# A change to a kernel

A Trainium2 kernel in raw Bass. Each change is traced through the code before it is run; then its result is given, and at the end why.

## The inputs

From the reference program:

~~~python
kernel_name = 'mk_adaln_d1_jaxref_r8_9651f8'
~~~

The reference program's inputs, by name, type and shape:

~~~text
L0_attn_x: float32 [16, 256, 128]
L0_attn_Wq: float32 [128, 128]
L0_attn_bq: float32 [128]
L0_attn_Wk: float32 [128, 128]
L0_attn_bk: float32 [128]
L0_attn_Wv: float32 [128, 128]
L0_attn_bv: float32 [128]
L0_attn_Wo: float32 [128, 128]
L0_attn_bo: float32 [128]
L0_attn_W1: float32 [128, 512]
L0_attn_b1: float32 [512]
L0_attn_W2: float32 [512, 128]
L0_attn_b2: float32 [128]
L0_attn_g1: float32 [128]
L0_attn_beta1: float32 [128]
L0_attn_g2: float32 [128]
L0_attn_beta2: float32 [128]
L0_ffn_W_r: float32 [128, 128]
L0_ffn_W_k: float32 [128, 128]
L0_ffn_W_v: float32 [128, 128]
L0_ffn_mu_r: float32 [128]
L0_ffn_mu_k: float32 [128]
L0_c: float32 [16, 128]
L0_wmod: float32 [128, 768]
~~~

## The kernel

This version passes the check below. Parts that the changes do not touch are left out, as marked.

~~~python
from contextlib import ExitStack
import numpy as np
import concourse.bass as bass
from concourse import mybir
F32 = mybir.dt.float32
BF16 = mybir.dt.bfloat16
ALU = mybir.AluOpType
ACT = mybir.ActivationFunctionType
S, L, D = 16, 256, 128
NC = L // 128
H, DH = 16, 8
FF = 4
# ... lines 13 to 22 stand in the diff
            return ctx.enter_context(nc.sbuf_tensor(name, shape, dt))
        def sem(name):
            return ctx.enter_context(nc.semaphore(name))
        banks = [ctx.enter_context(nc.psum_tensor(f"bank{i}", [128, 512], F32)) for i in range(8)]
        kqvo = sb("kqvo", [128, 4, D])
        wk, wq, wv, wo = (kqvo[:, i, :] for i in range(4))
        w12 = sb("w12", [128, 2, FF * 128])
        w1, w2 = w12[:, 0, :], w12[:, 1, :].rearrange("p (f d) -> p f d", f=FF)
        mix_w = sb("mix_w", [128, 3, D])
        wrT, wkT, wvT = (mix_w[:, i, :] for i in range(3))
        cols = sb("cols", [128, COLS])
        wmod = sb("wmod", [128, 6 * D])
        ident = sb("ident", [128, 128])
        ones = sb("ones", [128, 1])
        headmask = sb("headmask", [128, H, DH])
        power = sb("power", [128, NC])
# ... lines 39 to 41 left out
        b1_cols = sb("b1_cols", [128, FF])
        beta1_b2 = sb("beta1_b2", [128, 1])
# ... lines 44 to 48 left out
        modT = sb("modT", [128, KINDS, S])
# ... lines 50 to 57 left out
        part_mask = sb("part_mask", [3, 2])
        high = [sb(f"high{i}", [3, D], BF16) for i in range(2)]
# ... lines 60 to 67 stand in the diff
        k_sb = sb("k_sb", [128, NC, D])
# ... lines 69 to 74 left out
        ksum = a_sb[:, D:D + 1]
        kv_raw = sb("kv_raw", [128, D])
# ... lines 77 to 81 left out
        ny = sb("ny", [128, NC, D])
        x1T = sb("x1T", [128, L])
        hid = sb("hid", [128, FF, L])
        z1 = sb("z1", [128, NC, D])
        xb = sb("xb", [128, NC, D])
        x2 = [sb(f"x2_{p}", [128, NC, D]) for p in range(2)]
        n3 = sb("n3", [128, NC, D])
        keepT = sb("keepT", [128, 2, L])
        mixT = sb("mixT", [128, 2, L])
# ... lines 91 to 99 stand in the diff
        vare = {n: sb(f"vare_{n}", [128, NC]) for n in NORMS}
        rstd = {n: sb(f"rstd_{n}", [128, NC]) for n in NORMS}
        x_in = [sem(f"x_in{i}") for i in range(3)]
        cols_loaded, kq_loaded = sem("cols_loaded"), sem("kq_loaded")
# ... lines 104 to 111 stand in the diff
        warm_ok, gates_turned, rows_ok = sem("warm_ok"), sem("gates_turned"), sem("rows_ok")
        cols_mm, bv_mm, bias_mm, b1_mm = map(sem, ("cols_mm", "bv_mm", "bias_mm", "b1_mm"))
        bq_ok, b1_ok = sem("bq_ok"), sem("b1_ok")
        parts, cols_ok, bv_ok = sem("parts"), sem("cols_ok"), sem("bv_ok")
        gate_ok, shift_cols = sem("gate_ok"), sem("shift_cols")
# ... lines 117 to 119 left out
        (hT_ok, x1T_ok, expk_ok, expq_ok, attT_ok, hida_ok, hidb_ok, keep_ok, a_ok, tanh_ok, reluk_ok, ksq_ok) = map(
            sem, ("hT_ok x1T_ok expk_ok expq_ok attT_ok hida_ok hidb_ok keep_ok a_ok tanh_ok reluk_ok "
                 "ksq_ok").split())
        (n1_ok, ny_ok, n3_ok, k_ok, q_ok, wvm_ok, kvr_ok, den_ok, rden_ok, att_ok, z1_ok, x2_ok, mix_ok,
         prod_ok) = map(sem, ("n1_ok ny_ok n3_ok k_ok q_ok wvm_ok kvr_ok den_ok rden_ok att_ok z1_ok x2_ok mix_ok "
# ... lines 125 to 131 stand in the diff
        x_dram = a["x"].rearrange("s (c p) d -> p (s c) d", p=128)
        out_dram = out.rearrange("s (c p) d -> s p c d", p=128)
# ... lines 134 to 145 stand in the diff
            count = min(count, most)
            if count > 0:
                eng.wait_ge(signal, count)
        block = ctx.enter_context(nc.Block())
        @block.sync
        def _(sp):
            sp.dma_start(x_all[:, 0:NC, :], x_dram[:, 0:NC, :]).then_inc(x_in[0], 16)
            sp.dma_start(wmod[:, 0:2 * D], a["wmod"][:, 0:2 * D]).then_inc(wmod_loaded[0], 16)
            sp.dma_start(kqvo[:, 0:2, :], a["kqvo"][:, 0:2, :]).then_inc(kq_loaded, 16)
            sp.dma_start(kqvo[:, 2:4, :], a["kqvo"][:, 2:4, :]).then_inc(wvo_loaded, 16)
            sp.dma_start(x_all[:, NC:4 * NC, :], x_dram[:, NC:4 * NC, :]).then_inc(x_in[1], 16)
            sp.dma_start(wmod[:, 2 * D:], a["wmod"][:, 2 * D:]).then_inc(wmod_loaded[1], 16)
# ... lines 158 to 198 stand in the diff
            act.dma_start(cols[:, :], a["cols"]).then_inc(cols_loaded, 16)
            act.wait_ge(const_dve, 2)
            nc.scalar.activation(table_load[:, :], neg1[:, :], ACT.Tanh)
            act.dma_start(bias3[:, :], a["bk"].rearrange("(a d) -> a d", a=1).broadcast_to([3, D])).then_inc(bias_loaded, 16)
            act.wait_ge(cols_loaded, 16)
            nc.scalar.activation(tanh_c[:, :], cols[:, 0:S], ACT.Tanh, scale=0.5).then_inc(tanh_c_ok, 1)
            act.dma_start(mix_w[:, :, :], a["mix_w"]).then_inc(mix_loaded, 16)
# ... lines 206 to 211 stand in the diff
                    need(act, y_mm, sa - 1)
                    need(act, hT_mm, sa + 1)
                    nc.scalar.activation(hT[t % 2][:, :], banks[0][:, 0:L], ACT.Identity, scale=mod_col(CA, sa),
                                         bias=mod_col(SABO, sa)).then_inc(hT_ok, 1)
                if live(t - 2):
                    need(act, x1T_mm, sd + 1)
                    nc.scalar.activation(x1T[:, :], banks[7][:, 0:L], ACT.Identity, scale=cols[:, G1:G1 + 1],
                                         bias=beta1_b2[:, :]).then_inc(x1T_ok, 1)
                if live(t - 4):
                    need(act, mix_ok, sc)
# ... lines 222 to 232 stand in the diff
                    if t == 0:
# ... lines 234 to 260 left out
                if live(t - 4):
# ... lines 262 to 267 left out
                    nc.scalar.activation(tanh_r[:, :, :], chunked(banks[4]), ACT.Tanh, scale=0.5).then_inc(tanh_ok, 1)
                if t == 1:
                    act.wait_ge(gates_turned, 1)
# ... lines 271 to 278 stand in the diff
            nc.gpsimd.memset(headmask[:, :, :], 1.0).then_inc(const_pool, 1)
# ... lines 280 to 289 left out
            def norm_scale(name, count):
                need(pool, mv_ok[name], count)
                nc.gpsimd.tensor_tensor(vare[name][:, :], mv[name][:, :, 1], eps[:, :], ALU.add).then_inc(vare_ok[name], 1)
# ... lines 293 to 308 stand in the diff
                    nc.gpsimd.tensor_tensor(k_pair[:, :], k_sb[:, 0, :], k_sb[:, 1, :], ALU.add).then_inc(pair_ok, 1)
                y_first = t == S
                if y_first:
                    norm_scale("ny", sb_ + 1)
                if live(t - 3):
                    norm_scale("n3", sp_ + 1)
                if live(t):
                    need(pool, a_ok, sa + 1)
                    nc.gpsimd.tensor_tensor(kvs[:, D:D + H], headmask[:, :, 0], ksum.broadcast_to([128, H]),
                                            ALU.mult).then_inc(s16_ok, 1)
                if live(t - 1) and not y_first:
                    norm_scale("ny", sb_ + 1)
                if live(t):
                    need(pool, kvr_ok, sa + 1)
                    nc.gpsimd.tensor_tensor(kvs[:, 0:D], kv_raw[:, :], headmask[:, :, :].rearrange("p h d -> p (h d)"),
# ... lines 324 to 341 stand in the diff
            nc.vector.memset(ones[:, :], 1.0).then_inc(const_dve, 1)
            nc.vector.memset(neg1[:, :], -1.0).then_inc(const_dve, 1)
            nc.vector.memset(ones3[:, :], 0.0).then_inc(const_dve, 1)
            nc.vector.memset(eps[:, :], EPS_LN).then_inc(const_dve, 1)
# ... lines 346 to 349 left out
            def norm_stats(name, source):
                for c in range(NC):
                    ins = nc.vector.bn_stats(stats[name][:, c, :], source(c))
                ins.then_inc(stats_ok[name], 1)
            def norm_mv(name, count=None):
                if count is not None:
                    dve.wait_ge(const_dve, 1)
                    need(dve, stats_ok[name], count)
                for c in range(NC):
                    ins = nc.vector.bn_aggr(mv[name][:, c, :], stats[name][:, c, :])
                ins.then_inc(mv_ok[name], 1)
# ... lines 361 to 419 left out
            def shift_columns():
                dve.wait_ge(cols_ok, 2)
                for i in range(2):
                    mu = cols[:, MU + i:MU + i + 1]
                    nc.vector.tensor_scalar(modT[:, FIRST + i, :], modT[:, SB, :], mu, None, ALU.mult)
                    last = nc.vector.tensor_scalar(modT[:, MOVE + i, :], modT[:, CB, :], mu, None, ALU.mult)
                last.then_inc(shift_cols, 1)
                dve.wait_ge(shift_cols, 1)
                nc.vector.tensor_tensor(modT[:, KEEP:KEEP + 2, :], modT[:, CB:CB + 1, :].broadcast_to([128, 2, S]),
                                        modT[:, MOVE:MOVE + 2, :], ALU.subtract).then_inc(shift_cols, 1)
            def take_n3(t):
# ... lines 431 to 463 stand in the diff
                y = chunked(banks[1])
                z = chunked(banks[6])
                x2_p = x2[(t - 3) % 2]
                step_end(t - 1)
                def q_elu():
# ... lines 469 to 478 stand in the diff
                        last = nc.vector.tensor_tensor(att[:, c, :].rearrange("p (h d) -> p h d", h=H),
                                                       u[:, c, 0:D].rearrange("p (h d) -> p h d", h=H),
                                                       rden[:, c, :].unsqueeze(2).broadcast_to([128, H, DH]), ALU.mult)
                    last.then_inc(att_ok, 1)
# ... lines 483 to 499 left out
                if live(t - 1):
                    need(dve, den_ok, sb_ + 1)
# ... lines 502 to 516 stand in the diff
                    need(dve, expk_ok, sa + 1)
# ... lines 518 to 530 stand in the diff
                    norm_stats("n3", lambda c: x2_p[:, c, :])
                    if y_first:
                        norm_mv("ny", sb_ + 1)
                if t == 1:
# ... lines 535 to 548 stand in the diff
                    next_n1()
# ... lines 550 to 553 left out
                if live(t - 1) and not y_first:
                    norm_mv("ny", sb_ + 1)
                if t == 1:
# ... lines 557 to 569 stand in the diff
                if t == 1:
                    dve.wait_ge(b1_mm, 1)
# ... lines 572 to 578 stand in the diff
            def keep_warm(count):
                for _ in range(count):
                    nc.tensor.matmul(banks[7][:, 0:128], warm[:, :], warm[:, :], start=True, stop=True)
# ... lines 582 to 613 left out
            def transpose_in(bank, tile, signal):
                for c in range(NC):
                    last = nc.tensor.transpose(bank[:, c * 128:(c + 1) * 128], tile[:, c, :], ident[:, :])
                last.then_inc(signal, 1)
# ... lines 618 to 620 left out
            def feed_forward_out(f0, f1):
                for f in range(f0, f1):
                    for c in range(NC):
                        last = nc.tensor.matmul(banks[6][:, c * D:(c + 1) * D], hid[:, f, c * 128:(c + 1) * 128], w2[:, f, :],
                                                start=False, stop=(f == FF - 1 and c == NC - 1))
                return last
            def n3_transposes(t):
                sc = t - 4
                need(pe, n3_ok, sc + 1)
                need(pe, mix_ok, sc)
                transpose_in(banks[2], n3, h2T_mm)
            def mix_products(t):
                sc = t - 4
                if live(t - 4):
                    if sc == 0:
                        pe.wait_ge(mix_loaded, 16)
                    need(pe, attT_ok, sc + 4)
                    need(pe, mixk_ok, sc + 1)
                    nc.tensor.matmul(banks[0][:, 0:L], wkT, mixT[:, 1, :], start=True, stop=True).then_inc(kk_mm, 1)
                    need(pe, mix_ok, sc + 1)
                    need(pe, k_ok, sc + 5)
                    for c in range(NC):
                        last = nc.tensor.matmul(banks[4][:, c * D:(c + 1) * D], mixT[:, 0, c * 128:(c + 1) * 128], wrT,
                                                start=True, stop=True)
                    last.then_inc(r_mm, 1)
            def step(t):
# ... lines 647 to 667 left out
                if live(t - 2):
                    need(pe, ny_ok, sd + 1)
                    need(pe, hida_ok, sd)
                    transpose_in(banks[7], ny, x1T_mm)
# ... lines 672 to 683 stand in the diff
                    need(pe, q_ok, sb_ + 1)
                    need(pe, ny_ok, sb_)
                    for c in range(NC):
                        last = nc.tensor.matmul(banks[1][:, c * (D + H):(c + 1) * (D + H)], qT[:, c * 128:(c + 1) * 128],
# ... lines 688 to 736 left out
                if live(t):
                    need(pe, pair_ok, sa + 1)
                    nc.tensor.matmul(banks[3][:, D:D + 1], k_pair[:, :], ones[:, :], start=True, stop=True).then_inc(aks_mm, 1)
                    if t == 0:
                        keep_warm(2)
                if t == 1:
# ... lines 743 to 749 stand in the diff
                        need(pe, hida_ok, sd + 1)
# ... lines 751 to 754 left out
                if live(t):
                    need(pe, a_ok, sa + 1)
                    need(pe, wvm_ok, sa + 1)
# ... lines 758 to 781 stand in the diff
    nc = bacc.Bacc("TRN2", target_bir_lowering=False, num_devices=1)
# ... lines 783 to 804 left out
    scratch = {"bv": nc.dram_tensor("bv_rows_dram", (S, D), F32, kind="Internal").ap(),
               "rows": nc.dram_tensor("mod_rows_dram", (S, 3, D), F32, kind="Internal").ap()}
# ... lines 807 to 809 left out
~~~

## The check

Each version is built for the chip and then run in the instruction-level simulator with its race detector on. The run must end, and the outputs must be finite and agree with the reference within bounds. A version can fail by a data race, a semaphore race, a deadlock, NaN or inf, wrong values, a read of memory that it has not written, or a refusal by the build. The simulator fills memory that was never written with NaN and refuses most reads of bytes that still belong to an earlier tile. The race detector takes semaphore waits and drains, with what follows from them, as order. Queue order serves between TensorE's matmuls and transposes, except in the row-tile case below; on another engine it does not order a compute instruction's write after an earlier compute instruction's read, whatever the distance. It also counts as data races, when nothing orders them, two engines on one PSUM bank and 32-partition quadrant, reads included; two matmuls from different row tiles of one tiling mode into one bank and quadrant; and two Pool instructions in which different Q7 cores both read or both write the same 16 partitions, the cores being counted from each operand's start partition. A wait on an engine's compute instruction covers its earlier compute instructions. Most reads of SBUF or PSUM bytes last written under another tensor's name are refused, padding included.

## Change 1, to the kernel above

~~~diff
--- before.py
+++ after.py
@@ -13,10 +13,14 @@
 EPS_ATTN = 1e-6
 EPS_LN = 1e-5
 WARM = 8
-STEPS_DEEP = 4
+MIX_AT = 8
 G1, BETA1, MU, B1, BQ, B2, G2, BETA2, BO, COLS = (S + i for i in (0, 1, 2, 4, 8, 9, 10, 11, 12, 15))
 CA, CB, SA, SB, MOVE, KEEP, FIRST, SABO, KINDS = 0, 1, 2, 3, 4, 6, 8, 10, 11
 G_ROW, GB_ROW, GATE_ROW = range(3)
+R_W, K_W = range(2)
+BV_PARTS = ((0, 2), (2, 8), (8, 16))
+GM_PARTS = ((0, 2), (2, 6), (6, 11), (11, 16))
+LAST = S - 1
 def build(nc, a, out, scratch):
     with ExitStack() as ctx:
         def sb(name, shape, dt=F32):
@@ -60,8 +64,8 @@
         rest = sb("rest", [3, D])
         bias_parts = sb("bias_parts", [128, D], BF16)
         x_all = sb("x_all", [128, S * NC, D])
-        bv_row = [sb(f"bv_row{p}", [128, D]) for p in range(2)]
-        gm_rows = [sb(f"gm_rows{p}", [128, 3, D]) for p in range(2)]
+        bv_row = sb("bv_row", [128, S, D])
+        gm_rows = sb("gm_rows", [128, S, 3, D])
         n1 = [sb(f"n1_{p}", [128, NC, D]) for p in range(2)]
         hT = [sb(f"hT{p}", [128, L]) for p in range(2)]
         exp_k = sb("exp_k", [128, NC, D])
@@ -91,9 +95,16 @@
         tanh_r = sb("tanh_r", [128, NC, D])
         relu_k = sb("relu_k", [128, L])
         ksqT = sb("ksqT", [128, L])
-        wv_gate = sb("wv_gate", [128, D])
+        wv_gate = [sb(f"wv_gate{p}", [128, D]) for p in range(4)]
         prod = sb("prod", [128, NC, D])
-        out_sb = sb("out_sb", [128, NC, D])
+        out_sb = [sb(f"out_sb{p}", [128, NC, D]) for p in range(2)]
+        xb_last = sb("xb_last", [128, NC, D])
+        mix_now = sb("mix_now", [128, 2, D])
+        mix_prev = sb("mix_prev", [128, 2, D])
+        h2 = [sb(f"h2_{p}", [128, 1 + L]) for p in range(2)]
+        shift_n3 = sb("shift_n3", [128, NC])
+        relu_last, ksq_last = sb("relu_last", [128, L]), sb("ksq_last", [128, L])
+        tanh_last, prod_last, out_last = (sb(n, [128, NC, D]) for n in ("tanh_last", "prod_last", "out_last"))
         NORMS = ("n1", "ny", "z", "n3")
         stats = {n: sb(f"stats_{n}", [128, NC, 6]) for n in NORMS}
         mv = {n: sb(f"mv_{n}", [128, NC, 2]) for n in NORMS}
@@ -104,8 +115,8 @@
         wmod_loaded = [sem(f"wmod_loaded{i}") for i in range(2)]
         wvo_loaded, w12_loaded, mix_loaded = map(sem, ("wvo_loaded", "w12_loaded", "mix_loaded"))
         bv_loaded, bias_loaded, bv_stored, rows_stored = map(sem, ("bv_loaded", "bias_loaded", "bv_stored", "rows_stored"))
-        bv_in = [sem(f"bv_in{p}") for p in range(2)]
-        gm_in = [sem(f"gm_in{p}") for p in range(2)]
+        bv_in = [sem(f"bv_in{i}") for i in range(len(BV_PARTS))]
+        gm_in = [sem(f"gm_in{i}") for i in range(len(GM_PARTS))]
         stored = sem("stored")
         const_pool, const_dve = sem("const_pool"), sem("const_dve")
         tanh_c_ok, silu_ok = sem("tanh_c_ok"), sem("silu_ok")
@@ -125,7 +136,12 @@
                               "prod_ok").split())
         stats_ok = {n: sem(f"stats_ok_{n}") for n in NORMS}
         mv_ok = {n: sem(f"mv_ok_{n}") for n in NORMS}
-        mixk_ok, last_ok = sem("mixk_ok"), sem("last_ok")
+        mixk_ok, keepk_ok = sem("mixk_ok"), sem("keepk_ok")
+        hid_last, vare_last, shift_ok, mixw_ok = map(sem, ("hid_last", "vare_last", "shift_ok", "mixw_ok"))
+        x2_last, n3_last, z_last, h2T_last, kk_last, r_last, v_last, h2_ok, relu_last_ok, ksq_last_ok, tanh_last_ok, \
+            prod_last_ok, out_last_ok = ([sem(f"{n}{c}") for c in range(NC)] for n in (
+                "x2_last n3_last z_last h2T_last kk_last r_last v_last h2_ok relu_last_ok ksq_last_ok tanh_last_ok "
+                "prod_last_ok out_last_ok").split())
         s16_ok, kv_ok, xb_ok, wvg_ok, out_ok, pair_ok = map(sem, "s16_ok kv_ok xb_ok wvg_ok out_ok pair_ok".split())
         vare_ok = {n: sem(f"vare_ok_{n}") for n in NORMS}
         rstd_ok = {n: sem(f"rstd_ok_{n}") for n in NORMS}
@@ -134,12 +150,16 @@
         def chunked(bank):
             return bank[:, 0:NC * D].rearrange("p (c d) -> p c d", c=NC)
         def steps(step):
-            for t in range(S + STEPS_DEEP):
+            for t in range(S + 1):
                 step(t)
         def live(s):
             return 0 <= s < S
         def draining(t):
             return t >= S
+        def part_of(parts, s):
+            return next(i for i, (first, end) in enumerate(parts) if first <= s < end)
+        def gate_tile(s):
+            return wv_gate[s % 4]
         def hidden_bank(t):
             return banks[3] if draining(t) else banks[6]
         def need(eng, signal, count, most=S):
@@ -158,41 +178,30 @@
             sp.wait_ge(bv_ok, 1)
             sp.dma_start(scratch["bv"], bv_rows[:, :]).then_inc(bv_stored, 16)
             sp.wait_ge(bv_stored, 16)
-            def load_bv(t):
-                if not live(t):
-                    return
-                s, p = t, t % 2
-                need(sp, kvr_ok, s - 1)
-                sp.dma_start(bv_row[p][:, :], scratch["bv"][s:s + 1, :].broadcast_to([128, D])).then_inc(bv_in[p], 16)
-            def load_gm(t):
-                if not live(t):
-                    return
-                s, p = t, t % 2
-                need(sp, wvg_ok, s - 1)
-                sp.dma_start(gm_rows[p][:, :, :],
-                             scratch["rows"][s:s + 1, :, :].broadcast_to([128, 3, D])).then_inc(gm_in[p], 16)
-            def store(t):
-                if not live(t):
-                    return
-                s = t
-                need(sp, out_ok, s + 1)
-                if s == S - 1:
-                    sp.dma_start(out_dram[s, :, 0, :], out_sb[:, 0, :]).then_inc(stored, 16)
-                else:
-                    sp.dma_start(out_dram[s:s + 1, :, :, :].squeeze(0), out_sb[:, :, :]).then_inc(stored, 16)
+            def load_bv(i):
+                first, end = BV_PARTS[i]
+                sp.dma_start(bv_row[:, first:end, :],
+                             scratch["bv"][first:end, :].unsqueeze(0).broadcast_to([128, end - first, D])).then_inc(bv_in[i], 16)
+            def load_gm(i):
+                first, end = GM_PARTS[i]
+                sp.dma_start(gm_rows[:, first:end, :, :],
+                             scratch["rows"][first:end, :, :].unsqueeze(0).broadcast_to([128, end - first, 3, D])).then_inc(
+                                 gm_in[i], 16)
             load_bv(0)
+            sp.dma_start(w12[:, :, :], a["w12"]).then_inc(w12_loaded, 16)
             load_bv(1)
-            sp.dma_start(w12[:, :, :], a["w12"]).then_inc(w12_loaded, 16)
             sp.dma_start(x_all[:, 4 * NC:, :], x_dram[:, 4 * NC:, :]).then_inc(x_in[2], 16)
+            load_bv(2)
             sp.wait_ge(rows_ok, 1)
             sp.dma_start(scratch["rows"], mod_rows[:, :, :]).then_inc(rows_stored, 16)
             sp.wait_ge(rows_stored, 16)
-            def step(t):
-                if t > 0:
-                    load_bv(t + 1)
-                load_gm(t - 2)
-                store(t - 4)
-            steps(step)
+            for i in range(len(GM_PARTS)):
+                load_gm(i)
+            for s in range(LAST):
+                sp.wait_ge(out_ok, s + 1)
+                sp.dma_start(out_dram[s, :, :, :], out_sb[s % 2][:, :, :]).then_inc(stored, 16)
+            sp.wait_ge(out_last_ok[0], 1)
+            sp.dma_start(out_dram[LAST, :, 0, :], out_last[:, 0, :]).then_inc(stored, 16)
             sp.wait_ge(stored, 16 * (S + 1))
         @block.scalar
         def _(act):
@@ -206,6 +215,11 @@
             act.wait_ge(cols_ok, 1)
             def mod_col(kind, s):
                 return modT[:, kind, s:s + 1]
+            def keep_first(s):
+                nc.scalar.activation(keepT[:, :, 0:1], modT[:, FIRST:FIRST + 2, s:s + 1], ACT.Copy)
+            def keep(i, s):
+                nc.scalar.activation(keepT[:, i, 1:L], banks[2][:, 0:L - 1], ACT.Identity, scale=mod_col(KEEP + i, s),
+                                     bias=mod_col(SB, s)).then_inc((keep_ok, keepk_ok)[i], 1)
             def step(t):
                 sa, sb_, sd, sc = t, t - 1, t - 2, t - 4
                 if live(t):
@@ -222,11 +236,9 @@
                     need(act, h2T_mm, sc + 1)
                     if sc == 0:
                         act.wait_ge(shift_cols, 2)
-                    nc.scalar.activation(keepT[:, :, 0:1], modT[:, FIRST:FIRST + 2, sc:sc + 1], ACT.Copy)
-                    for i in range(2):
-                        last = nc.scalar.activation(keepT[:, i, 1:L], banks[2][:, 0:L - 1], ACT.Identity,
-                                                    scale=mod_col(KEEP + i, sc), bias=mod_col(SB, sc))
-                    last.then_inc(keep_ok, 1)
+                    keep_first(sc)
+                    keep(K_W, sc)
+                    keep(R_W, sc)
                 if live(t):
                     need(act, k_mm, sa + 1)
                     nc.scalar.activation(exp_k[:, :, :], chunked(banks[4]), ACT.Exp, bias=neg1[:, :]).then_inc(expk_ok, 1)
@@ -271,8 +283,65 @@
                     nc.scalar.activation(mod_rows[:, :, :], banks[2][0:S, D:4 * D].rearrange("p (k d) -> p k d", k=3),
                                          ACT.Copy).then_inc(rows_ok, 1)
             steps(step)
-            act.wait_ge(last_ok, 2)
-            act.dma_start(out_dram[S - 1, :, 1, :], out_sb[:, 1, :]).then_inc(stored, 16)
+            def squared_relu(bank, relu, square, part, relu_signal, signal, count):
+                nc.scalar.activation(relu[:, part], bank[:, part], ACT.Relu).then_inc(relu_signal, 1)
+                act.wait_ge(relu_signal, count)
+                nc.scalar.activation(square[:, part], relu[:, part], ACT.Square).then_inc(signal, 1)
+            s13, s14 = LAST - 2, LAST - 1
+            whole, c0, c1 = slice(0, L), slice(0, 128), slice(128, L)
+            act.wait_ge(mix_ok, s13)
+            keep_first(s13)
+            act.wait_ge(x1T_mm, S)
+            nc.scalar.activation(x1T[:, :], banks[7][:, 0:L], ACT.Identity, scale=cols[:, G1:G1 + 1],
+                                 bias=beta1_b2[:, :]).then_inc(x1T_ok, 1)
+            act.wait_ge(h2T_mm, s13 + 1)
+            keep(K_W, s13)
+            act.wait_ge(w1a_mm, S)
+            for f in range(FF):
+                if f == 2:
+                    act.wait_ge(w1b_mm, S)
+                bank = banks[3] if f >= 2 else banks[7]
+                nc.scalar.activation(hid[:, f, :], bank[:, f % 2 * L:(f % 2 + 1) * L], ACT.Relu,
+                                     bias=b1_cols[:, f:f + 1]).then_inc(hid_last, 1)
+            keep(R_W, s13)
+            act.wait_ge(shift_ok, 1)
+            for c in range(NC):
+                last = nc.scalar.activation(n3[:, c, :], x2[s14 % 2][:, c, :], ACT.Identity, scale=rstd["n3"][:, c:c + 1],
+                                            bias=shift_n3[:, c:c + 1])
+            last.then_inc(n3_ok, 1)
+            act.wait_ge(kk_mm, s13 + 1)
+            squared_relu(banks[0], relu_k, ksqT, whole, reluk_ok, ksq_ok, s13 + 1)
+            act.wait_ge(h2T_mm, s14 + 1)
+            nc.scalar.activation(h2[0][:, 1:1 + L], banks[2][:, 0:L], ACT.Identity, scale=mod_col(CB, s14),
+                                 bias=mod_col(SB, s14)).then_inc(h2_ok[0], 1)
+            act.wait_ge(r_mm, s13 + 1)
+            act.wait_ge(prod_ok, s13)
+            nc.scalar.activation(tanh_r[:, :, :], chunked(banks[4]), ACT.Tanh, scale=0.5).then_inc(tanh_ok, 1)
+            def h2_of_last(c):
+                act.wait_ge(h2T_last[c], 1)
+                nc.scalar.activation(h2[1][:, 1 + c * 128:1 + (c + 1) * 128], banks[(7, 3)[c]][:, 0:128], ACT.Identity,
+                                     scale=mod_col(CB, LAST), bias=mod_col(SB, LAST)).then_inc(h2_ok[1], 1)
+            def squared_relu_of_last(c):
+                act.wait_ge(kk_last[c], 1)
+                squared_relu(banks[(0, 2)[c]], relu_last, ksq_last, (c0, c1)[c], relu_last_ok[c], ksq_last_ok[c], 1)
+            def tanh_of_last(c):
+                act.wait_ge(r_last[c], 1)
+                nc.scalar.activation(tanh_last[:, c, :], banks[(4, 1)[c]][:, c * D:(c + 1) * D], ACT.Tanh,
+                                     scale=0.5).then_inc(tanh_last_ok[c], 1)
+            h2_of_last(0)
+            act.wait_ge(kk_mm, s14 + 1)
+            act.wait_ge(v_mm, s13 + 1)
+            squared_relu(banks[0], relu_k, ksqT, whole, reluk_ok, ksq_ok, s14 + 1)
+            h2_of_last(1)
+            act.wait_ge(r_mm, s14 + 1)
+            act.wait_ge(prod_ok, s14)
+            nc.scalar.activation(tanh_r[:, :, :], chunked(banks[4]), ACT.Tanh, scale=0.5).then_inc(tanh_ok, 1)
+            squared_relu_of_last(0)
+            tanh_of_last(0)
+            squared_relu_of_last(1)
+            tanh_of_last(1)
+            act.wait_ge(out_last_ok[1], 1)
+            act.dma_start(out_dram[LAST, :, 1, :], out_last[:, 1, :]).then_inc(stored, 16)
         @block.gpsimd
         def _(pool):
             nc.gpsimd.memset(ident[:, :], 0.0).then_inc(const_pool, 1)
@@ -293,16 +362,31 @@
                 need(pool, vare_ok[name], count)
                 nc.gpsimd.tensor_tensor(rstd[name][:, :], vare[name][:, :], power[:, :], ALU.pow).then_inc(rstd_ok[name], 1)
             norm_scale("n1", 1)
+            def gate_weights(s):
+                need(pool, v_mm, s - 3)
+                pool.wait_ge(gm_in[part_of(GM_PARTS, s)], 16)
+                nc.gpsimd.tensor_tensor(gate_tile(s)[:, :], wvT, gm_rows[:, s, GATE_ROW, :], ALU.mult).then_inc(wvg_ok, 1)
+            def x_plus_shift(s, tile):
+                pool.wait_ge(gm_in[part_of(GM_PARTS, s)], 16)
+                nc.gpsimd.tensor_tensor(tile[:, :, :], x_all[:, NC * s:NC * (s + 1), :],
+                                        gm_rows[:, s, GB_ROW:GB_ROW + 1, :].broadcast_to([128, NC, D]),
+                                        ALU.add).then_inc(xb_ok, 1)
+            def take_out(s):
+                need(pool, stored, 16 * (s - 1))
+                need(pool, prod_ok, s + 1)
+                nc.gpsimd.tensor_tensor(out_sb[s % 2][:, :, :], x2[s % 2][:, :, :], prod[:, :, :], ALU.add).then_inc(out_ok, 1)
             def step(t):
                 sa, sb_, sd, sp_, sc = t, t - 1, t - 2, t - 3, t - 4
                 if live(t + 1):
                     norm_scale("n1", sa + 2)
                 if live(t - 4):
-                    need(pool, v_mm, sc)
                     if sc == 0:
                         pool.wait_ge(mix_loaded, 16)
-                    nc.gpsimd.tensor_tensor(wv_gate[:, :], wvT, gm_rows[t % 2][:, GATE_ROW, :],
-                                            ALU.mult).then_inc(wvg_ok, 1)
+                    gate_weights(sc)
+                if t == S:
+                    x_plus_shift(LAST, xb_last)
+                    for s in range(LAST - 2, S):
+                        gate_weights(s)
                 if live(t):
                     need(pool, aks_mm, sa)
                     need(pool, k_ok, sa + 1)
@@ -324,18 +408,35 @@
                                             ALU.mult).then_inc(kv_ok, 1)
                 if live(t - 2):
                     need(pool, x2_ok, sd)
-                    need(pool, gm_in[t % 2], 16 * (sd // 2 + 1), 16 * S)
-                    nc.gpsimd.tensor_tensor(xb[:, :, :], x_all[:, NC * sd:NC * (sd + 1), :],
-                                            gm_rows[t % 2][:, GB_ROW:GB_ROW + 1, :].broadcast_to([128, NC, D]),
-                                            ALU.add).then_inc(xb_ok, 1)
-                    norm_scale("z", sd + 1)
+                    x_plus_shift(sd, xb)
+                    if t < S:
+                        norm_scale("z", sd + 1)
+                    else:
+                        tail_scale("z", slice(0, NC), 1)
                 if live(t - 4):
-                    need(pool, stored, 16 * sc, 16 * S)
-                    need(pool, prod_ok, sc + 1)
-                    part = slice(0, 1) if sc == S - 1 else slice(0, NC)
-                    nc.gpsimd.tensor_tensor(out_sb[:, part, :], x2[t % 2][:, part, :], prod[:, part, :],
-                                            ALU.add).then_inc(out_ok, 1)
+                    take_out(sc)
+                if t == MIX_AT:
+                    nc.gpsimd.tensor_tensor(mix_now[:, :, :], mix_w[:, 0:2, :],
+                                            cols[:, MU:MU + 2].unsqueeze(2).broadcast_to([128, 2, D]),
+                                            ALU.mult).then_inc(mixw_ok, 1)
+                    pool.wait_ge(mixw_ok, 1)
+                    nc.gpsimd.tensor_tensor(mix_prev[:, :, :], mix_w[:, 0:2, :], mix_now[:, :, :],
+                                            ALU.subtract).then_inc(mixw_ok, 1)
+                    for i in range(2):
+                        nc.gpsimd.memset(h2[i][:, 0:1], 0.0).then_inc(mixw_ok, 1)
+            def tail_scale(name, part, count):
+                pool.wait_ge(vare_last, count)
+                nc.gpsimd.tensor_tensor(rstd[name][:, part], vare[name][:, part], power[:, part],
+                                        ALU.pow).then_inc(rstd_ok[name], 1)
             steps(step)
+            first, second = slice(0, 1), slice(1, 2)
+            tail_scale("n3", slice(0, NC), 2)
+            tail_scale("z", first, 3)
+            tail_scale("z", second, 4)
+            tail_scale("n3", first, 5)
+            tail_scale("n3", second, 6)
+            take_out(LAST - 2)
+            take_out(LAST - 1)
         @block.vector
         def _(dve):
             nc.vector.memset(warm[:, :], 1.0).then_inc(warm_ok, 1)
@@ -431,33 +532,43 @@
                 sp_ = t - 3
                 need(dve, h2T_mm, sp_)
                 normalise("n3", n3, lambda c: x2[(t - 3) % 2][:, c, :], sp_ + 1, n3_ok)
+            def centred(s):
+                z = chunked(banks[6])
+                need(dve, mv_ok["z"], s + 1)
+                dve.wait_ge(gm_in[part_of(GM_PARTS, s)], 16)
+                for c in range(NC):
+                    last = nc.vector.scalar_tensor_tensor(z1[:, c, :], z[:, c, :], mv["z"][:, c, 0:1],
+                                                          gm_rows[:, s, G_ROW, :], ALU.subtract, ALU.mult)
+                last.then_inc(z1_ok, 1)
+            def middle(s):
+                need(dve, xb_ok, s + 1)
+                need(dve, out_ok, s - 1)
+                need(dve, z1_ok, s + 1)
+                need(dve, rstd_ok["z"], s + 1)
+                for c in range(NC):
+                    last = nc.vector.scalar_tensor_tensor(x2[s % 2][:, c, :], z1[:, c, :], rstd["z"][:, c:c + 1],
+                                                          xb[:, c, :], ALU.mult, ALU.add)
+                last.then_inc(x2_ok, 1)
             def step_end(t):
                 sd, sc = t - 2, t - 4
                 z = chunked(banks[6])
                 if live(t - 2):
                     need(dve, z_mm, sd + 1)
                     norm_stats("z", lambda c: z[:, c, :])
-                z_first = t == S + 1
-                if z_first:
+                if live(t - 4):
+                    gated(sc)
+                if live(t - 2):
                     norm_mv("z", sd + 1)
-                    take_n3(t)
-                if live(t - 4):
-                    need(dve, tanh_ok, sc + 1)
-                    need(dve, v_mm, sc + 1)
-                    if sc == S - 1:
-                        dve.wait_ge(out_ok, S - 1)
-                        dve.wait_ge(stored, 16 * (S - 1))
-                        for c, signal in enumerate((prod_ok, last_ok)):
-                            nc.vector.scalar_tensor_tensor(prod[:, c, :], tanh_r[:, c, :], 1.0, banks[5][:, c * D:(c + 1) * D],
-                                                           ALU.add, ALU.mult).then_inc(signal, 1)
-                        dve.wait_ge(last_ok, 1)
-                        nc.vector.tensor_tensor(out_sb[:, 1, :], x2[(S - 1) % 2][:, 1, :], prod[:, 1, :],
-                                                ALU.add).then_inc(last_ok, 1)
-                    else:
-                        nc.vector.scalar_tensor_tensor(prod[:, :, :], tanh_r[:, :, :], 1.0, chunked(banks[5]), ALU.add,
-                                                       ALU.mult).then_inc(prod_ok, 1)
-                if live(t - 2) and not z_first:
-                    norm_mv("z", sd + 1)
+            def gated(s):
+                need(dve, tanh_ok, s + 1)
+                need(dve, v_mm, s + 1)
+                need(dve, out_ok, s)
+                nc.vector.scalar_tensor_tensor(prod[:, :, :], tanh_r[:, :, :], 1.0, chunked(banks[5]), ALU.add,
+                                               ALU.mult).then_inc(prod_ok, 1)
+            def mix_half(i, s):
+                need(dve, (keep_ok, keepk_ok)[i], s + 1)
+                nc.vector.scalar_tensor_tensor(mixT[:, i, :], banks[2][:, 0:L], modT[:, MOVE + i, s:s + 1],
+                                               keepT[:, i, :], ALU.mult, ALU.add).then_inc((mix_ok, mixk_ok)[i], 1)
             def step(t):
                 sa, sb_, sd, sp_, sc = t, t - 1, t - 2, t - 3, t - 4
                 u = banks[1][:, 0:NC * (D + H)].rearrange("p (c e) -> p c e", c=NC)
@@ -469,10 +580,6 @@
                     need(dve, expq_ok, sa + 1)
                     nc.vector.scalar_tensor_tensor(qT[:, :], exp_q[:, :], 1.0, relu_q[:, :], ALU.min,
                                                    ALU.add).then_inc(q_ok, 1)
-                def mix(i):
-                    need(dve, keep_ok, sc + 1)
-                    nc.vector.scalar_tensor_tensor(mixT[:, i, :], banks[2][:, 0:L], modT[:, MOVE + i, sc:sc + 1],
-                                                   keepT[:, i, :], ALU.mult, ALU.add).then_inc((mix_ok, mixk_ok)[i], 1)
                 def attention():
                     need(dve, rden_ok, sb_ + 1)
                     for c in range(NC):
@@ -502,15 +609,11 @@
                     nc.vector.reciprocal(rden[:, :, :], den[:, :, :]).then_inc(rden_ok, 1)
                 if t == S:
                     attention()
-                if draining(t) and t != S + 2:
-                    mix(1)
-                    mix(0)
+                if draining(t):
+                    mix_half(K_W, sc)
+                    mix_half(R_W, sc)
                 if live(t - 3):
-                    need(dve, rstd_ok["z"], sp_ + 1)
-                    for c in range(NC):
-                        last = nc.vector.scalar_tensor_tensor(z1[:, c, :], z[:, c, :], mv["z"][:, c, 0:1],
-                                                              gm_rows[(t - 3) % 2][:, G_ROW, :], ALU.subtract, ALU.mult)
-                    last.then_inc(z1_ok, 1)
+                    centred(sp_)
                 if live(t - 1) and not draining(t):
                     attention()
                 if live(t):
@@ -518,13 +621,7 @@
                     nc.vector.scalar_tensor_tensor(k_sb[:, :, :], exp_k[:, :, :], 1.0, chunked(banks[4]), ALU.min,
                                                    ALU.max).then_inc(k_ok, 1)
                 if live(t - 3):
-                    need(dve, xb_ok, sp_ + 1)
-                    need(dve, out_ok, sp_ - 1)
-                    need(dve, z1_ok, sp_ + 1)
-                    for c in range(NC):
-                        last = nc.vector.scalar_tensor_tensor(x2_p[:, c, :], z1[:, c, :], rstd["z"][:, c:c + 1],
-                                                              xb[:, c, :], ALU.mult, ALU.add)
-                    last.then_inc(x2_ok, 1)
+                    middle(sp_)
                     if y_first:
                         y_stats()
                     need(dve, x2_ok, sp_ + 1)
@@ -535,14 +632,10 @@
                     second_columns()
                     gate_columns()
                 if live(t - 4) and not draining(t):
-                    mix(1)
-                    mix(0)
-                if t == S + 2:
-                    mix(1)
+                    mix_half(K_W, sc)
+                    mix_half(R_W, sc)
                 if live(t - 3):
                     norm_mv("n3", sp_ + 1)
-                if t == S + 2:
-                    mix(0)
                 if t < 3:
                     q_elu()
                 if live(t + 1) and not (t == 1):
@@ -557,13 +650,15 @@
                     next_n1()
                 if y_first:
                     normalise("ny", ny, lambda c: y[:, c, :], sb_ + 1, ny_ok)
-                if live(t - 3) and not (t == S + 1):
+                if t == S:
+                    gated(sc)
+                if live(t - 3):
                     take_n3(t)
                 if live(t):
                     need(dve, a_ok, sa + 1)
-                    need(dve, bv_in[t % 2], 16 * (sa // 2 + 1), 16 * S)
+                    need(dve, bv_in[part_of(BV_PARTS, sa)], 16, 16)
                     need(dve, kv_mm, sa + 1)
-                    nc.vector.scalar_tensor_tensor(kv_raw[:, :], bv_row[t % 2][:, :], ksum, banks[3][:, 0:D],
+                    nc.vector.scalar_tensor_tensor(kv_raw[:, :], bv_row[:, sa, :], ksum, banks[3][:, 0:D],
                                                    ALU.mult, ALU.add).then_inc(kvr_ok, 1)
                 if live(t - 1) and not y_first:
                     normalise("ny", ny, lambda c: y[:, c, :], sb_ + 1, ny_ok)
@@ -572,7 +667,85 @@
                     nc.vector.tensor_tensor(b1_cols[:, :], cols[:, B1:B1 + FF], banks[6][:, 0:FF], ALU.subtract).then_inc(b1_ok, 1)
                     shift_columns()
             steps(step)
-            step_end(S + STEPS_DEEP - 1)
+            s13, s14 = LAST - 2, LAST - 1
+            def stats_of(name, source, c):
+                nc.vector.bn_stats(stats[name][:, c, :], source).then_inc(stats_ok[name], 1)
+            def mv_of(name, c, count):
+                dve.wait_ge(stats_ok[name], count)
+                nc.vector.bn_aggr(mv[name][:, c, :], stats[name][:, c, :]).then_inc(mv_ok[name], 1)
+            def vare_of(name, part, count):
+                dve.wait_ge(mv_ok[name], count)
+                nc.vector.tensor_scalar(vare[name][:, part], mv[name][:, part, 1], EPS_LN, None, ALU.add).then_inc(vare_last, 1)
+            def z_of_last(c):
+                return banks[(6, 1)[c]][:, c * D:(c + 1) * D]
+            def z_norm_of_last(c):
+                dve.wait_ge(z_last[c], 1)
+                stats_of("z", z_of_last(c), c)
+                mv_of("z", c, S + c)
+                vare_of("z", slice(c, c + 1), S + c)
+            def centred_last(c):
+                nc.vector.scalar_tensor_tensor(z1[:, c, :], z_of_last(c), mv["z"][:, c, 0:1], gm_rows[:, LAST, G_ROW, :],
+                                               ALU.subtract, ALU.mult).then_inc(z1_ok, 1)
+            def middle_last(c):
+                dve.wait_ge(xb_ok, S)
+                dve.wait_ge(out_ok, s13)
+                dve.wait_ge(z1_ok, S + c)
+                dve.wait_ge(rstd_ok["z"], S + c)
+                nc.vector.scalar_tensor_tensor(x2[LAST % 2][:, c, :], z1[:, c, :], rstd["z"][:, c:c + 1], xb_last[:, c, :],
+                                               ALU.mult, ALU.add).then_inc(x2_last[c], 1)
+            def n3_norm_of_last(c):
+                dve.wait_ge(x2_last[c], 1)
+                stats_of("n3", x2[LAST % 2][:, c, :], c)
+                mv_of("n3", c, S + c)
+                vare_of("n3", slice(c, c + 1), S + c)
+            def n3_of_last(c):
+                dve.wait_ge(h2T_mm, S - 1)
+                dve.wait_ge(rstd_ok["n3"], S + c)
+                nc.vector.tensor_scalar(n3[:, c, :], x2[LAST % 2][:, c, :], mv["n3"][:, c, 0:1], rstd["n3"][:, c:c + 1],
+                                        ALU.subtract, ALU.mult).then_inc(n3_last[c], 1)
+            def gated_last(c):
+                dve.wait_ge(tanh_last_ok[c], 1)
+                dve.wait_ge(v_last[c], 1)
+                nc.vector.scalar_tensor_tensor(prod_last[:, c, :], tanh_last[:, c, :], 1.0,
+                                               banks[(5, 6)[c]][:, c * D:(c + 1) * D], ALU.add,
+                                               ALU.mult).then_inc(prod_last_ok[c], 1)
+            def out_of_last(c):
+                dve.wait_ge(prod_last_ok[c], 1)
+                nc.vector.tensor_tensor(out_last[:, c, :], x2[LAST % 2][:, c, :], prod_last[:, c, :],
+                                        ALU.add).then_inc(out_last_ok[c], 1)
+            z = chunked(banks[6])
+            dve.wait_ge(z_mm, LAST)
+            norm_stats("z", lambda c: z[:, c, :])
+            norm_mv("z", LAST)
+            vare_of("z", slice(0, NC), LAST)
+            centred(s14)
+            mix_half(K_W, s13)
+            middle(s14)
+            dve.wait_ge(x2_ok, LAST)
+            norm_stats("n3", lambda c: x2[s14 % 2][:, c, :])
+            norm_mv("n3", LAST)
+            vare_of("n3", slice(0, NC), LAST)
+            z_norm_of_last(0)
+            mix_half(R_W, s13)
+            dve.wait_ge(rstd_ok["n3"], LAST)
+            nc.vector.scalar_tensor_tensor(shift_n3[:, :], mv["n3"][:, :, 0], -1.0, rstd["n3"][:, :], ALU.mult,
+                                           ALU.mult).then_inc(shift_ok, 1)
+            centred_last(0)
+            z_norm_of_last(1)
+            middle_last(0)
+            dve.wait_ge(n3_ok, LAST)
+            n3_norm_of_last(0)
+            centred_last(1)
+            middle_last(1)
+            n3_norm_of_last(1)
+            n3_of_last(0)
+            gated(s13)
+            n3_of_last(1)
+            gated(s14)
+            gated_last(0)
+            out_of_last(0)
+            gated_last(1)
+            out_of_last(1)
         @block.tensor
         def _(pe):
             pe.wait_ge(warm_ok, 1)
@@ -672,12 +845,7 @@
                 if live(t - 4):
                     if sc == 0:
                         pe.wait_ge(rows_ok, 1)
-                    if t == S + 2:
-                        keep_warm(2)
-                    if not (t == S + 3):
-                        n3_transposes(t)
-                    if t >= S + 2:
-                        keep_warm(5)
+                    n3_transposes(t)
                 if live(t - 1):
                     need(pe, s16_ok, sb_ + 1)
                     need(pe, kv_ok, sb_ + 1)
@@ -743,7 +911,6 @@
                     hidden_bias()
                     turn_gates()
                 mix_products(t)
-                z_first = t == S + 1
                 if live(t - 2):
                     if draining(t):
                         need(pe, z1_ok, sd)
@@ -758,24 +925,108 @@
                     nc.tensor.matmul(banks[3][:, 0:D], a_sb[:, 0:D], wv_mod[:, :], start=True, stop=True).then_inc(kv_mm, 1)
                 if live(t - 2):
                     feed_forward_out(0, 2)
-                if z_first:
-                    need(pe, hidb_ok, sd + 1)
-                    feed_forward_out(2, FF).then_inc(z_mm, 1)
-                if t == S + 2:
-                    n3_transposes(t + 1)
                 if live(t - 4):
                     need(pe, ksq_ok, sc + 1)
                     need(pe, wvg_ok, sc + 1)
                     need(pe, q_ok, sc + 5)
+                    need(pe, prod_ok, sc)
                     for c in range(NC):
-                        last = nc.tensor.matmul(banks[5][:, c * D:(c + 1) * D], ksqT[:, c * 128:(c + 1) * 128], wv_gate[:, :],
+                        last = nc.tensor.matmul(banks[5][:, c * D:(c + 1) * D], ksqT[:, c * 128:(c + 1) * 128], gate_tile(sc)[:, :],
                                                 start=True, stop=True)
                     last.then_inc(v_mm, 1)
-                if live(t - 2) and not z_first:
+                if live(t - 2):
                     if draining(t):
                         need(pe, hidb_ok, sd + 1)
                     feed_forward_out(2, FF).then_inc(z_mm, 1)
             steps(step)
+            s13, s14 = LAST - 2, LAST - 1
+            def tokens(c):
+                return slice(c * 128, (c + 1) * 128)
+            pe.wait_ge(ny_ok, S)
+            pe.wait_ge(hida_ok, LAST)
+            transpose_in(banks[7], ny, x1T_mm)
+            n3_transposes(s13 + 4)
+            pe.wait_ge(x1T_ok, S)
+            pe.wait_ge(hidb_ok, LAST)
+            for f in range(FF):
+                bank = banks[3] if f >= 2 else banks[7]
+                last = nc.tensor.matmul(bank[:, f % 2 * L:(f % 2 + 1) * L], w1[:, f * 128:(f + 1) * 128], x1T[:, :],
+                                        start=True, stop=True)
+                if f % 2 == 1:
+                    last.then_inc((w1a_mm, w1b_mm)[f // 2], 1)
+            pe.wait_ge(z1_ok, LAST)
+            for c in range(NC):
+                dest = banks[(6, 1)[c]][:, c * D:(c + 1) * D]
+                nc.tensor.matmul(dest, x1T[:, tokens(c)], ident[:, :], start=True, stop=False, is_transpose=True)
+                for f in range(FF):
+                    if c == 0:
+                        pe.wait_ge(hid_last, f + 1)
+                    last = nc.tensor.matmul(dest, hid[:, f, tokens(c)], w2[:, f, :], start=False, stop=(f == FF - 1))
+                last.then_inc(z_last[c], 1)
+            def value_product(s):
+                pe.wait_ge(ksq_ok, s + 1)
+                pe.wait_ge(wvg_ok, s + 1)
+                pe.wait_ge(prod_ok, s)
+                for c in range(NC):
+                    last = nc.tensor.matmul(banks[5][:, c * D:(c + 1) * D], ksqT[:, tokens(c)], gate_tile(s)[:, :],
+                                            start=True, stop=True)
+                last.then_inc(v_mm, 1)
+            def key_product(bank, tile, first, count):
+                nc.tensor.matmul(bank[:, first:first + count], mix_now[:, K_W, :], tile[:, 1 + first:1 + first + count],
+                                 start=True, stop=False)
+                return nc.tensor.matmul(bank[:, first:first + count], mix_prev[:, K_W, :], tile[:, first:first + count],
+                                        start=False, stop=True)
+            def receptance_product(bank, tile, c):
+                nc.tensor.matmul(bank[:, c * D:(c + 1) * D], tile[:, 1 + c * 128:1 + (c + 1) * 128], mix_now[:, R_W, :],
+                                 start=True, stop=False)
+                return nc.tensor.matmul(bank[:, c * D:(c + 1) * D], tile[:, tokens(c)], mix_prev[:, R_W, :], start=False,
+                                        stop=True)
+            def transpose_last(c):
+                pe.wait_ge(n3_last[c], 1)
+                pe.wait_ge(hid_last, FF)
+                nc.tensor.transpose(banks[(7, 3)[c]][:, 0:128], n3[:, c, :], ident[:, :]).then_inc(h2T_last[c], 1)
+            def key_last(c):
+                pe.wait_ge(h2_ok[1], c + 1)
+                if c == 0:
+                    pe.wait_ge(reluk_ok, LAST)
+                else:
+                    pe.wait_ge(h2_ok[0], 1)
+                key_product(banks[(0, 2)[c]], h2[1], c * 128, 128).then_inc(kk_last[c], 1)
+            def receptance_last(c):
+                if c == 0:
+                    pe.wait_ge(tanh_ok, LAST)
+                else:
+                    pe.wait_ge(z1_ok, S + 1)
+                receptance_product(banks[(4, 1)[c]], h2[1], c).then_inc(r_last[c], 1)
+            def value_last(c):
+                pe.wait_ge(ksq_last_ok[c], 1)
+                pe.wait_ge(wvg_ok, S)
+                if c == 0:
+                    pe.wait_ge(prod_ok, LAST)
+                nc.tensor.matmul(banks[(5, 6)[c]][:, c * D:(c + 1) * D], ksq_last[:, tokens(c)], gate_tile(LAST)[:, :],
+                                 start=True, stop=True).then_inc(v_last[c], 1)
+            mix_products(s13 + 4)
+            pe.wait_ge(n3_ok, LAST)
+            pe.wait_ge(mix_ok, s13 + 1)
+            transpose_in(banks[2], n3, h2T_mm)
+            value_product(s13)
+            pe.wait_ge(h2_ok[0], 1)
+            pe.wait_ge(mixw_ok, 4)
+            pe.wait_ge(reluk_ok, s13 + 1)
+            key_product(banks[0], h2[0], 0, L).then_inc(kk_mm, 1)
+            transpose_last(0)
+            pe.wait_ge(tanh_ok, s13 + 1)
+            for c in range(NC):
+                last = receptance_product(banks[4], h2[0], c)
+            last.then_inc(r_mm, 1)
+            transpose_last(1)
+            key_last(0)
+            value_product(s14)
+            key_last(1)
+            receptance_last(0)
+            value_last(0)
+            receptance_last(1)
+            value_last(1)
 def kernel(**inputs):
     import concourse.bacc as bacc
     from concourse.bass_utils import run_bass_kernel_spmd
~~~

### Trace

1. The hunks in order.
 - Constants: STEPS_DEEP goes; MIX_AT=8, part tables and LAST=15 arrive.
 - Buffers: bv_row becomes [128,16,128], gm_rows [128,16,3,128], wv_gate four tiles, out_sb two tiles; new xb_last, mix_now, mix_prev, h2, shift_n3 and the *_last tiles.
 - Semaphores: bv_in has 3, gm_in 4; last_ok goes; keepk_ok and the *_last lists arrive.
 - Steps: t runs 0..16 instead of 0..19.
 - SP: part loads, then 15 stores and half a store.
 - ACT: keep is split, then a tail. Pool: gate_weights, x_plus_shift, take_out, tail_scale.
 - DVE: centred, middle, gated, mix_half, then a tail. PE: a tail on banks 0 to 7.

2. Space. Bytes per partition: bv_row grows from 1024 to 8192, gm_rows from 3072 to 24576. wv_gate adds 1536, out_sb 1024, xb_last, mix_now and mix_prev 3072, h2 2056, relu_last and ksq_last 2048, three last tiles 3072. Growth is about 41.5 KB. Known large tiles: x_all 16384, kqvo 2048, w12 4096, wmod 3072, and some thirty 1 KB tiles. The sum is far below 208 KiB.

3. Semaphore number. The lists add 13*2=26, plus about 9 others, against 256 in hardware. Printed names number about 100 before the change. The total with left-out lines stays below 150.

4. Loop end at t=16. Live there: t-1=15, t-2=14, t-3=13, t-4=12. So attention of 15, the hidden layer of 14, middle of 13 and mix of 12 are in the loop. DVE's step_end(t-1) at t=16 means step_end(15): z of 13, gated(11). gated(12) stands under `if t == S`. The tail starts with z of 14: `dve.wait_ge(z_mm, LAST)`, 15 increments for s=0..14. Complete.

5. Pool order in the loop. take_out(sc) at t waits prod_ok >= sc+1. Within steps, gated(sc) is in step_end(t), which DVE runs at step t+1 before its other work. Pool at t waits there, then goes on to t+1. Before the change it did likewise. At t=16 Pool's take_out(12) needs prod_ok 13, given by gated(12) at t=16. tail_scale("z", all, 1) comes before it, and waits vare_last 1, which DVE gives only in its tail after z_mm 15. Does DVE need anything from Pool behind it? gated(13) needs out_ok 13, from take_out(12), but comes much later. middle(14) needs out_ok 13 and rstd z 15. After tail_scale, take_out(12) runs with prod_ok already 13. No cycle.

6. Pool gates at t=16. gate_weights(12) waits v_mm >= 9; then 13, 14, 15 wait v_mm 10, 11, 12. Value product 11 is PE work of t=15, so v_mm 12 is met without step 16. It reads ksq_ok 12 and prod_ok 11: prod 11 means gated(10), in step_end(14), DVE step 15. Fine. gate_tile(15) is wv_gate[3], last read by product 11, which v_mm 12 covers.

7. prod order. gated(s) waits out_ok >= s, so take_out(s-1) has read prod. gated(13) in the tail needs out_ok 13, take_out(12): met. gated(14) needs out_ok 14 from take_out(13), which stands after tail_scale n3 first and second, counts 5 and 6. DVE's vare_of order is z14 (1), n3 of 14 (2), z15 c0 (3), z15 c1 (4), n3 c0 (5), n3 c1 (6). Pool consumes 2,3,4,5,6 in that order. DVE gives all six before gated(13). Closed.

8. tail_scale operands. `power[:, part]`, vare slices and rstd are all SBUF, legal for GpSimd. vare was earlier written by Pool, and DVE now overwrites it. vare_of waits mv_ok only; are Pool's earlier read and write of vare["z"] ordered? Pool's last was norm_scale("z",14), whose rstd_ok["z"]=14 DVE awaited in middle(13). For n3, Pool's norm_scale("n3",14) was awaited through rstd by take_n3(16), as far as `normalise` waits; its body is left out. Between tail calls, vare z c0 after the whole z: middle(14) waited rstd 15.
 rstd["n3"] is rewritten at first (5) after ACT read it for n3 of 14; DVE's `dve.wait_ge(n3_ok, LAST)` precedes n3_norm_of_last(0), and shift_n3's read of rstd and mv is awaited by ACT through shift_ok, so n3_ok covers it. rstd z rewritten at 3: middle(14) read it, and DVE's n3 stats waited x2_ok 15 before vare 3. mv z c0 is rewritten by z_norm_of_last(0) after that wait, and centred(14)'s reads are covered by middle's z1_ok wait. Closed.

9. stats_ok counts. stats_ok z: 15 whole, then S+c = 16, 17. mv_ok and z1_ok likewise 16, 17. x2_ok stays 15. norm_mv's `need` caps at 16. z1_ok: centred_last(0) gives 16; middle_last(0) waits 16. receptance_last(1) waits 17, z1's c1 read of bank 1. centred_last(0) runs without a visible mv wait, yet vare_of waited mv_ok z 16 first. z1 c0 overwritten after middle(14): x2_ok wait.

10. x2[15%2]=x2[1], formerly s=13, read by take_out(13). middle_last waits `out_ok, s13` = 13, meaning take_out(0..12). Is take_out(13), which reads x2[13%2]=x2[1], ordered before? S=16, LAST=15, s13=LAST-2=13. take_out(13) adds x2[1]+prod of 13 and is the 14th out_ok. middle_last(0) overwrites x2[1][:,0,:] before gated(13) has even given prod. Pool's take_out(13) then reads x2 of 15. Is that so? middle(s) waits `out_ok, s - 1`: for s=15 that is 14, and the tail has 13. In middle_last the target is `x2[LAST % 2][:, c, :]`; take_out reads `x2[s % 2]`. Does x2 have more slots? `x2 = [... for p in range(2)]`, two. So x2 of 13 is gone.

11. Test of that finding. Could take_out(13) run before middle_last? DVE issues gated(13) after n3_of_last(0), after middle_last(0) and (1). take_out(13) waits prod_ok 14, given by gated(13) alone. So on every schedule out_sb[1] for sample 13 is x2 of 15 plus prod of 13. Check of numbering: take_out(LAST - 2) is 13, `s13, s14 = LAST - 2, LAST - 1`. Is sample 13 already out in the loop? The loop's take_out covers sc up to 12 only. So sample 13 is wrong.

12. Is it also a race? Read after write: middle_last(1) increments x2_last[1]; DVE waits it in n3_norm_of_last(1) before gated(13), whose prod_ok Pool awaits. So the Pool read is ordered after the write, and no race is reported there. Values are finite: x2 of 15 is real data.

13. Other races that could come first. keep(K_W,13) writes keepT[1] while DVE mix_half(K_W,12) read it: ACT waited mix_ok 13, and K precedes R on DVE. n3 rewritten by ACT for 14: it needs the transposes of 13 done; keep waited h2T_mm 14. x2[0] for 14: out_ok 13 covers take_out(12). prod_last, out_last are fresh.
 Bank 2: key_last(1) writes c1 after h2_ok[0], ACT's read; mix_half(R_W,13) read it and PE waited mix_ok 14. Bank 7: transpose_last waits hid_last 4. h2_of_last(0) reads bank 7 after h2T_last[0]. Bank 3: transpose_last(1) writes after hid_last 4, and h2_of_last(1) reads it after h2T_last[1]. Bank 6: hidden z reads of 14 at centred(14), PE waits z1_ok 15; value_last(1) writes bank 6 after ksq_last_ok[1], which follows h2_of_last(1), n3_last[1], issued after centred_last(0) whose z1_ok 16 middle_last(0) awaited. Bank 1: attention and ny of 15 were read before ny_ok 16. Closed.

14. Deadlock. PE's value_product(14) waits prod_ok 14, gated(13), which needs tanh 14 and v_mm 14; ACT waits v_mm 14 before the relu. gated(13) precedes n3_of_last(1), and transpose_last(1) precedes value_product(14) on PE; neither needs the other backward. ACT's h2_of_last(1) follows n3_of_last(1). tanh 14 waits prod_ok 14. No cycle.

15. Weighing. The ordered overwrite of x2[1] before take_out(13) is certain on every schedule and finite, with no race report on those bytes. The first thing met should be wrong values in sample 13; the lesser risk is a race in left-out lines.

Verdict before the run: it gives wrong values (chance of passing: 6 in 100).

### Result

The version failed with a semaphore race.

~~~text
SemaphoreRace: Pool (I-877) waits for semaphore $121 stored >= 16, which can be met by SP (I-74) (incremented it to 16) and also by SP (I-76) (incremented it to 32): on hardware the wait may pass after either.
~~~

## Trying a fix

Pool's `stored >= 16` is take_out's wait. SP sends stores 0 and 1 once out_ok reaches 1 and 2, without waiting between them, and both add 16 to `stored`: I-74 reaches 16, I-76 reaches 32. For sample 2 the count cannot tell them apart, so out_sb[0] may still be read. The new two-slot wait with `16 * (s - 1)` set this off; it also lost the cap `16 * S`, so `need` clips later counts to 16. One semaphore per slot, with the cap restored, keeps stores overlapping. Two further slips are mended: step 10's overwrite of x2[1], which needs a third tile because waiting for out_ok 14 would deadlock; and mix_half(K_W) awaiting only keepk_ok, letting DVE and ACT's keep(R_W) read bank 2 together when draining.

~~~diff
--- before.py
+++ after.py
@@ -90,4 +90,5 @@
         xb = sb("xb", [128, NC, D])
         x2 = [sb(f"x2_{p}", [128, NC, D]) for p in range(2)]
+        x2_end = sb("x2_end", [128, NC, D])
         n3 = sb("n3", [128, NC, D])
         keepT = sb("keepT", [128, 2, L])
@@ -119,4 +120,5 @@
         gm_in = [sem(f"gm_in{i}") for i in range(len(GM_PARTS))]
         stored = sem("stored")
+        slot_stored = [sem(f"slot_stored{p}") for p in range(2)]
         const_pool, const_dve = sem("const_pool"), sem("const_dve")
         tanh_c_ok, silu_ok = sem("tanh_c_ok"), sem("silu_ok")
@@ -200,8 +202,10 @@
             for s in range(LAST):
                 sp.wait_ge(out_ok, s + 1)
-                sp.dma_start(out_dram[s, :, :, :], out_sb[s % 2][:, :, :]).then_inc(stored, 16)
+                sp.dma_start(out_dram[s, :, :, :], out_sb[s % 2][:, :, :]).then_inc(slot_stored[s % 2], 16)
             sp.wait_ge(out_last_ok[0], 1)
             sp.dma_start(out_dram[LAST, :, 0, :], out_last[:, 0, :]).then_inc(stored, 16)
-            sp.wait_ge(stored, 16 * (S + 1))
+            for p in range(2):
+                sp.wait_ge(slot_stored[p], 16 * ((LAST + 1 - p) // 2))
+            sp.wait_ge(stored, 32)
         @block.scalar
         def _(act):
@@ -373,5 +377,5 @@
                                         ALU.add).then_inc(xb_ok, 1)
             def take_out(s):
-                need(pool, stored, 16 * (s - 1))
+                need(pool, slot_stored[s % 2], 16 * (s // 2), 16 * S)
                 need(pool, prod_ok, s + 1)
                 nc.gpsimd.tensor_tensor(out_sb[s % 2][:, :, :], x2[s % 2][:, :, :], prod[:, :, :], ALU.add).then_inc(out_ok, 1)
@@ -567,5 +571,5 @@
                                                ALU.mult).then_inc(prod_ok, 1)
             def mix_half(i, s):
-                need(dve, (keep_ok, keepk_ok)[i], s + 1)
+                need(dve, keep_ok, s + 1)
                 nc.vector.scalar_tensor_tensor(mixT[:, i, :], banks[2][:, 0:L], modT[:, MOVE + i, s:s + 1],
                                                keepT[:, i, :], ALU.mult, ALU.add).then_inc((mix_ok, mixk_ok)[i], 1)
@@ -692,9 +696,9 @@
                 dve.wait_ge(z1_ok, S + c)
                 dve.wait_ge(rstd_ok["z"], S + c)
-                nc.vector.scalar_tensor_tensor(x2[LAST % 2][:, c, :], z1[:, c, :], rstd["z"][:, c:c + 1], xb_last[:, c, :],
+                nc.vector.scalar_tensor_tensor(x2_end[:, c, :], z1[:, c, :], rstd["z"][:, c:c + 1], xb_last[:, c, :],
                                                ALU.mult, ALU.add).then_inc(x2_last[c], 1)
             def n3_norm_of_last(c):
                 dve.wait_ge(x2_last[c], 1)
-                stats_of("n3", x2[LAST % 2][:, c, :], c)
+                stats_of("n3", x2_end[:, c, :], c)
                 mv_of("n3", c, S + c)
                 vare_of("n3", slice(c, c + 1), S + c)
@@ -702,5 +706,5 @@
                 dve.wait_ge(h2T_mm, S - 1)
                 dve.wait_ge(rstd_ok["n3"], S + c)
-                nc.vector.tensor_scalar(n3[:, c, :], x2[LAST % 2][:, c, :], mv["n3"][:, c, 0:1], rstd["n3"][:, c:c + 1],
+                nc.vector.tensor_scalar(n3[:, c, :], x2_end[:, c, :], mv["n3"][:, c, 0:1], rstd["n3"][:, c:c + 1],
                                         ALU.subtract, ALU.mult).then_inc(n3_last[c], 1)
             def gated_last(c):
@@ -712,5 +716,5 @@
             def out_of_last(c):
                 dve.wait_ge(prod_last_ok[c], 1)
-                nc.vector.tensor_tensor(out_last[:, c, :], x2[LAST % 2][:, c, :], prod_last[:, c, :],
+                nc.vector.tensor_tensor(out_last[:, c, :], x2_end[:, c, :], prod_last[:, c, :],
                                         ALU.add).then_inc(out_last_ok[c], 1)
             z = chunked(banks[6])
~~~

On each slot's semaphore, store s follows take_out(s), whose wait already counted stores up to s-2; no increment is left unordered. The final waits add up: 8 and 7 stores, plus 32 for the halves. x2_end costs 1 KB. Waiting for keep_ok delays DVE, but ACT's keep(R_W) needs nothing that DVE's tail produces, so no cycle is expected. The main risk is a further race that the first error hid, in left-out lines or the long tail. Chance of passing: 66 in 100.

The patched version passed the check.

The run confirms the patched version as a whole; no hunk was tested alone, and it was not run on a chip. The semaphores per slot cure the reported race and keep two buffers in use. The try says that x2 needs a third tile, but that holds only for the order of the tail as written: `x2_end` is one way, and moving both `gated(13)` and Pool's `take_out(13)` ahead, with a wait for `out_ok` 14, could be another (not run). Waiting for `keep_ok` gives up the early K half in the tail, leaving `keepk_ok` unawaited. `middle_last`'s wait for `out_ok` no longer guards a tile and could go.

## Why change 1 failed

The kernel before used `need(pool, stored, 16 * sc, 16 * S)`: all earlier stores had to finish before the one `out_sb` was rewritten, so one whole-sample store was in flight at a time.

The deciding rule is in the message, and the Trainium skill's DMA page agrees: increments of two DMAs in flight on one semaphore mix, so a count below their total does not prove that the first has landed. A chip would be exposed too (not run): Pool could overwrite `out_sb` while a store still reads it.

The trace in hindsight. No step examined the `stored` wait. Steps 5 and 7 handled `take_out` only through `prod_ok` and `out_ok`, and step 1 merely counted the stores. Step 9 noted that "`need` caps at 16" but did not apply it to a DMA count; the removed `16 * S` argument showed the loss.

Step 13's "Closed" is also false: it did not weigh ACT's `keep(R_W,13)` against DVE's `mix_half(K_W,13)`. Both read bank 2, and the check counts two engines' reads there as a race. Up to t=15 DVE's wait for `expk_ok` comes before `mix_half` and covers both keeps; at t=16 and in the tail no printed wait does. The patched version waits for `keep_ok` there.

The overwrite of x2 in steps 10 and 11 follows from the code, though no run shows it; the patched version avoids it. Step 15 wrongly ranked it first, and placed the remaining risk of a race in left-out lines, although the faulty wait is printed.

To carry over. When a single output buffer becomes two, check for each wait on a store count that every increment it does not count is ordered after the wait or after the increments it does count; a semaphore per slot is one way to get this. Also evaluate every changed wait through its helper's cap, here `min(count, most)` with `most=S` against counts in sixteens.
